# A change to a kernel

A Trainium2 kernel in raw Bass. Each change is traced through the code before it is run; then its result is given, and at the end why.

## The inputs

From the reference program:

~~~python
kernel_name = 'mk_cond_seq_d4_seqx_r8_7ae296'
~~~

The reference program's inputs, by name, type and shape:

~~~text
x: float32 [32, 128, 144]
cond_1152: float32 [32, 144]
L0_cond_g1: float32 [1]
L0_cond_g2: float32 [1]
L0_cond_qkv_w: float32 [432, 144]
L0_cond_qkv_b: float32 [432]
L0_cond_qg: float32 [1]
L0_cond_kg: float32 [1]
L0_cond_proj_w: float32 [144, 144]
L0_cond_proj_b: float32 [144]
L0_cond_fc1_w: float32 [576, 144]
L0_cond_fc1_b: float32 [576]
L0_cond_fc2_w: float32 [144, 576]
L0_cond_fc2_b: float32 [144]
L0_cond_ada_w: float32 [864, 144]
L0_cond_ada_b: float32 [864]
L1_cond_w_qkv: float32 [144, 432]
L1_cond_b_qkv: float32 [432]
L1_cond_w_proj: float32 [144, 144]
L1_cond_b_proj: float32 [144]
L1_cond_w_fc1: float32 [144, 576]
L1_cond_b_fc1: float32 [576]
L1_cond_w_fc2: float32 [576, 144]
L1_cond_b_fc2: float32 [144]
L1_cond_w_ada: float32 [144, 864]
L1_cond_b_ada: float32 [864]
L2_cond_qkv_w: float32 [144, 432]
L2_cond_qkv_b: float32 [432]
L2_cond_out_w: float32 [144, 144]
L2_cond_out_b: float32 [144]
L2_cond_w1: float32 [144, 576]
L2_cond_b1: float32 [576]
L2_cond_w2: float32 [576, 144]
L2_cond_b2: float32 [144]
L2_cond_ada_w: float32 [144, 864]
L2_cond_ada_b: float32 [864]
L3_cond_qkv_w: float32 [144, 432]
L3_cond_qkv_b: float32 [432]
L3_cond_proj_w: float32 [144, 144]
L3_cond_proj_b: float32 [144]
L3_cond_fc1_w: float32 [144, 576]
L3_cond_fc1_b: float32 [576]
L3_cond_fc2_w: float32 [576, 144]
L3_cond_fc2_b: float32 [144]
L3_cond_ada_w: float32 [144, 864]
L3_cond_ada_b: float32 [864]
~~~

## The kernel

This version passes the check below. Parts that the changes do not touch are left out, as marked.

~~~python
from contextlib import ExitStack
import concourse.bass as bass
from concourse import mybir
F32 = mybir.dt.float32
BF16 = mybir.dt.bfloat16
ALU = mybir.AluOpType
ACT = mybir.ActivationFunctionType
AX_X = mybir.AxisListType.X
LAYERS = 4
FLOW = "aaat"
KINDS = "a" * LAYERS
SEQS, TOK, DIM = 32, 128, 144
# ... lines 13 to 24 left out
QKM = 96
QKT = 2 * DIM // QKM
# ... lines 27 to 54 left out
def ok(g):
    return 0 <= g < NG
def flow_is(g, flow):
    return ok(g) and flow_of(g) == flow
def normed_heads(g):
    return ok(g) and layer_of(g) == 0
USES = {
    "T2_0": ("lin", 1, "h2_ready", 3), "OD2": ("lin", 0, "oT_ready", 2), "T2_1": ("lin", 0, "h2_ready", 7),
    "V0": ("lin", 1, "v_ready", 0), "V1": ("lin", 1, "v_ready", 1),
    "OD3": ("lin", 0, "oT_ready", 3), "mT2": ("lin", 1, "mT_copied", 2),
    "F0": ("lin", 0, "gelu_ready", 0), "F1": ("lin", 1, "gelu_ready", 1),
    "F2": ("lin", 0, "gelu_ready", 2), "F3": ("lin", 1, "gelu_ready", 3), "F4": ("lin", 0, "gelu_ready", 4),
    "PJ1": ("lin", 1, "proj_gated", 1), "mT3": ("lin", 0, "mT_copied", 3),
    "M0": ("lin", 1, "mlp_gated", 0), "OD0": ("lin", 0, "oT_ready", 0),
    "T1_0": ("lin", 1, "h1_ready", 3), "T1_1": ("lin", 0, "h1_ready", 7), "mT0": ("lin", 0, "mT_copied", 0),
    "OD1": ("lin", 1, "oT_ready", 1), "M1": ("lin", 0, "mlp_gated", 1),
    "PJ0": ("lin", 1, "proj_gated", 0), "mT1": ("lin", 0, "mT_copied", 1),
    "N": ("score", 1, "norm_max", 0),
}
for _i in range(STEPS):
    USES[f"S{_i}"] = ("score", _i % 2, "max_done", _i)
for _T in range(QKT):
    USES[f"Q{_T}"] = ("score", 0, "qk_taken", _T)
    USES[f"X{_T}"] = ("score", (0, 1, 1)[_T], "qk_scaled", _T)
BANK = {name: use[:2] for name, use in USES.items()}
def uses_of(g):
    J, L, M, P, Q = g + 1, g + 2, g + 3, g - 1, g - 2
    scores = {pair: [(f"S{2 * pair}", of), (f"S{2 * pair + 1}", of)] for pair, of in
              ((0, J), (1, J), (2, J), (3, J), (4, J), (5, g), (6, g), (7, g))}
    t, late = flow_is(J, "t"), normed_heads(L)
    order = [("T2_0", Q), ("OD2", P), ("Q1", L), ("T2_1", Q)]
    order += scores[5] + ([("V1", g)] if flow_is(g, "a") else []) + ([("V0", J)] if t else [])
    order += [("Q2", L), ("OD3", P), ("mT2", g)] + ([("V1", J)] if t else [])
    order += [("F0", Q), ("F1", Q)] + scores[6] + [("F2", Q), ("F3", Q)] + scores[7] + [("F4", Q)]
# ... lines 89 to 95 stand in the diff
USE_BEFORE = {}
_last = {}
for _use in [use for g in BODIES for use in uses_of(g)]:
    USE_BEFORE[_use] = _last.get(BANK[_use[0]])
    _last[BANK[_use[0]]] = _use
W_QK, W_V, W_F1 = 0, 2 * DIM, 3 * DIM
W_COLS = 3 * DIM + HIDDEN
ONES = 8
CONSTS = 4 + 1 + QKM // HEADS + 2 + 1 + 1
MASKS = 6 + 2 + 3
PER_GROUP = {
    "exp_table": 1, "gelu_table": 1,
    "n1_stats": GB, "n1_aggr": GB, "n1_var": 3, "n1_rstd": 1, "n1_ready": GB + 1,
    "n2_stats": GB, "n2_aggr": GB, "n2_var": 3, "n2_rstd": 1, "n2_ready": GB + 1,
    "h1_parts": 4, "h2_parts": 4,
    "t1_done": 2, "t2_done": 2,
    "h1_ready": 8, "h2_ready": 8,
    "qk_done": QKT, "qk_taken": QKT, "qk_high": QKT, "qk_mid": QKT, "qk_low": QKT,
    "v_done": 2, "v_ready": 2,
    "score_done": STEPS, "max_done": STEPS, "max_high": GB, "max_low": GB,
    "mT_done": GB, "mT_copied": GB,
    "st_done": STEPS, "exp_done": STEPS, "pv_done": STEPS,
    "o_copied": GB, "o_tok_done": GB, "o_recip": GB, "o_normed": GB, "o_flip_done": GB, "oT_ready": GB,
    "proj_done": 2, "proj_gated": 2, "x_attn": 2,
    "fc1_done": FCT, "gelu_ready": FCT, "fc2_done": 2, "mlp_gated": 2, "x_mlp": 2,
    "mods1": 2, "mods2": 2,
    "v_mixed": 4, "ordered_q": PIECES // 2, "ordered_q_late": PIECES // 2, "ordered_k": PIECES,
    "qk_rest": QKT, "qk_sq": QKT, "norm_done": 1, "norm_max": 1, "norm_ln": 1, "norm_exp": 1, "norm_y2": 1, "norm_t": 1,
    "norm_y": 1, "spread_done": QKT, "qk_scaled": QKT,
# ... lines 125 to 131 left out
def blocks_kernel(nc, t, out):
    ctx = ExitStack()
    with ctx:
# ... lines 135 to 164 left out
        part_high = sb("part_high", [QKM, QKT, GT], BF16)
        part_mid = sb("part_mid", [QKM, QKT, GT], BF16)
        part_low = sb("part_low", [QKM, QKT, GT], BF16)
        qk_rest = sb("qk_rest", [QKM, QKT, GT])
# ... lines 169 to 188 left out
        gated = [sb(f"gated{i}", [128, 2, 2 * DIM]) for i in range(2)]
        gelu = sb("gelu", [128, FCT, GT])
        pick = sb("pick", [QKM, QKT, 2 * HEADS])
# ... lines 192 to 194 left out
        n0 = QKT * GT
        qk_raw = norm_room[0:QKM, 0:n0].rearrange("p (t n) -> p t n", t=QKT)
# ... lines 197 to 237 left out
        S = {name: ctx.enter_context(nc.semaphore(name)) for name in [*PER_GROUP, *PER_GROUP_DMA]}
# ... lines 239 to 242 left out
        def need(eng, name, g, k):
            unit, n = (1, PER_GROUP[name]) if name in PER_GROUP else (16, PER_GROUP_DMA[name])
            if name in TOKEN_ONLY:
                g = g - FIRST_TOKEN_GROUP
            value = unit * (n * g + k + 1)
            if value > 0 and g < NG:
                eng.wait_ge(S[name], value)
# ... lines 250 to 254 left out
        def pair_of(g, h):
            at = first_seq(g) + 2 * h
            return x[:, at:at + 2, :].rearrange("p b n -> p (b n)")
# ... lines 258 to 275 left out
        def _(eng):
# ... lines 277 to 295 left out
            def load_gates(g, w):
                if not ok(g):
                    return
                need(eng, ("proj_gated", "mlp_gated")[w], g - 1, 1)
                at = first_seq(g)
                src = gates_dram[layer_of(g), w, at:at + GB].rearrange("b n -> (b n)")
                eng.dma_start(gates[:, w, :, :].rearrange("p b n -> p (b n)"), src.partition_broadcast(128))\
                   .then_inc(S[f"gates{w}_loaded"], 16)
            def store_parts(L):
                if not ok(L):
                    return
                for i, (part, ready) in enumerate(((part_high, "qk_high"), (part_mid, "qk_mid"),
                                                   (part_low, "qk_low"))):
                    need(eng, ready, L, QKT - 1)
                    if i == 0:
                        need(eng, "stack_loaded", L - 2, STACK_LOADS - 1)
                    for s, T, p0, p1 in ((0, 0, 0, QKM), (0, 1, 0, DIM - QKM), (1, 1, DIM - QKM, QKM), (1, 2, 0, QKM)):
                        copies = (Q_PARTS, K_PARTS)[s]
                        at = [c for c in range(len(copies)) if copies[c] == i]
                        step = (at[1] - at[0] if len(at) > 1 else 1) * DIM
                        r = at[0] * DIM + T * QKM + p0 - s * DIM
                        rows = stack_dram[L % 2][s].rearrange("r h n -> (r h) n")
                        if len(at) == 1:
                            eng.dma_start(rows[r:r + p1 - p0, :], part[p0:p1, T, :]).then_inc(S["parts_stored"], 16)
                        else:
                            dst = bass.AP(rows.tensor, rows.offset + r * GT,
                                          [[GT, p1 - p0], [step * GT, len(at)], [1, GT]])
                            src = part[p0:p1, T, :].rearrange("p (o n) -> p o n", o=1)\
                                .broadcast_to([p1 - p0, len(at), GT])
                            eng.dma_start(dst, src).then_inc(S["parts_stored"], 16)
# ... lines 326 to 366 left out
                need(eng, "v_stored", J, GB - 1)
                need(eng, "v_mixed", J - 1, 3)
                eng.dma_start(v_mix[:, :, :].rearrange("p (f b) n -> p f (b n)", f=2),
                              v_dram.rearrange("f h t d -> f (h t d)").rearrange("f (r c) -> r f c", r=128))\
                   .then_inc(S["v_loaded"], 16)
            def load_max(g, b):
                if not flow_is(g, "a"):
                    return
                need(eng, "mT_copied", g, b)
                if b == 0:
                    need(eng, "stack_loaded", g, STACK_LOADS - 1)
                for f in range(2):
                    at = f * HALF
                    row = f * HALF + MAX_ROW
                    eng.dma_start(stack[g % 2][0][row:row + 2, :].rearrange("r (h n) -> r h n", n=GT)
                                  [:, :, b * TOK:(b + 1) * TOK], max_T[at:at + HEADS, b, :]).then_inc(S[f"m_loaded{b}"], 16)
            def store_out(g):
                if not ok(g) or layer_of(g) < LAYERS - 1:
                    return
                need(eng, "x_mlp", g, 1)
                at = first_seq(g)
                eng.dma_start(out[at:at + GB].rearrange("b t d -> t b d"), x[:, at:at + GB, :])\
                   .then_inc(setup["out"], 16)
            eng.wait_ge(setup["pads"], 64)
            eng.wait_ge(setup["mods_done"], LAYERS)
            def body(g):
                J, L = g + 1, g + 2
                if L in (FIRST_TOKEN_GROUP, FIRST_TOKEN_GROUP + 1):
# ... lines 395 to 401 stand in the diff
                store_out(g - 3)
# ... lines 403 to 411 stand in the diff
            eng.wait_ge(setup["out"], 16 * GROUPS)
        @block.gpsimd
        def _(eng):
            eng.memset(ident[:, :], 0.0).then_inc(setup["const"], 1)
            eng.memset(pick[:, :, :], 0.0).then_inc(setup["const"], 1)
            eng.memset(spread[:, :], 0.0).then_inc(setup["const"], 1)
            eng.memset(neg_half[:, :], -0.5).then_inc(setup["const"], 1)
            eng.wait_ge(setup["const"], 4)
            eng.affine_select(out=ident[:, :], in_=ident[:, :], compare_op=ALU.not_equal, fill=1.0,
                              base=0, pattern=[[-1, 128]], channel_multiplier=1).then_inc(setup["const"], 1)
            heads = pick[:, :, :].rearrange("p t (s h) -> p t s h", s=2)
            for a in range(QKM // HEADS):
                eng.affine_select(out=heads, in_=heads, compare_op=ALU.not_equal, fill=1.0, base=-a * HEADS,
                                  pattern=[[0, QKT], [0, 2], [-1, HEADS]], channel_multiplier=1)\
                   .then_inc(setup["const"], 1)
                eng.wait_ge(setup["const"], 6 + a)
            eng.affine_select(out=heads[:, :, 0, :], in_=heads[:, :, 0, :], compare_op=ALU.is_ge, fill=0.0,
                              base=DIM - 1, pattern=[[-QKM, QKT], [0, HEADS]], channel_multiplier=-1)\
               .then_inc(setup["const"], 1)
            eng.affine_select(out=heads[:, :, 1, :], in_=heads[:, :, 1, :], compare_op=ALU.is_ge, fill=0.0,
                              base=-DIM, pattern=[[QKM, QKT], [0, HEADS]], channel_multiplier=1)\
               .then_inc(setup["const"], 1)
            rows = spread[:, :].rearrange("m (s d h) -> m s d h", s=2, d=HD)
            eng.affine_select(out=rows, in_=rows, compare_op=ALU.not_equal, fill=1.0, base=0,
                              pattern=[[-HEADS, 2], [0, HD], [-1, HEADS]], channel_multiplier=1)\
               .then_inc(setup["const"], 1)
            eng.tensor_copy(ident_b[:, :], ident[:, :]).then_inc(setup["const"], 1)
# ... lines 439 to 473 left out
            def add_mlp(g, h):
# ... lines 475 to 477 left out
                eng.tensor_tensor(pair_of(g, h), pair_of(g, h), gated[1][:, h, :], ALU.add).then_inc(S["x_mlp"], 1)
# ... lines 479 to 495 left out
            def body(g):
                J, L, M, P, Q = g + 1, g + 2, g + 3, g - 1, g - 2
                if not normed_heads(L):
                    low(L, 1)
                    low(L, 2)
                mods_of(P, 1)
                mods_of(M, 0)
                order_keys(J, 0)
                rstd_of(M, 0)
                order_keys(J, 1)
                add_mlp(Q, 0)
                rstd_of(P, 1)
                order_keys(J, 2)
                order_keys(J, 3)
                add_mlp(Q, 1)
                if normed_heads(L):
                    for T in range(QKT):
                        low(L, T)
                if not normed_heads(M):
                    low(M, 0)
# ... lines 516 to 518 left out
        def _(eng):
# ... lines 520 to 573 left out
            def exponentials(g, pair):
                if not ok(g):
                    return
                for i in (2 * pair, 2 * pair + 1):
                    need(eng, "st_done", g, i)
                    if i >= PBUFS:
                        need(eng, "pv_done", g, i - PBUFS)
                    else:
                        need(eng, "pv_done", g - 1, i - PBUFS + STEPS)
                    eng.activation(probs[:, i % PBUFS, :], st_bank[i % 2][:, :], ACT.Exp, scale=float(HD) ** -0.5)\
                       .then_inc(S["exp_done"], 1)
            def square(L, T):
                need(eng, "qk_taken", L, T)
                if T == 0:
                    need(eng, "qk_low", L - 1, QKT - 1)
                eng.activation(qk_sq[:, T, :], qk_raw[:, T, :], ACT.Square).then_inc(S["qk_sq"], 1)
# ... lines 590 to 596 left out
            def high(L, T):
# ... lines 598 to 601 left out
                if normed_heads(L):
                    need(eng, "qk_scaled", L, T)
                    src = qk_raw[:, T, :]
                else:
                    need(eng, "qk_done", L, T)
                    src = bank_of(f"Q{T}")[0:QKM, :]
# ... lines 608 to 630 left out
            def order_queries(g, b):
                if not flow_is(g, "t"):
                    return
                need(eng, "stack_loaded", g, STACK_LOADS - 1)
                if b == 2:
                    need(eng, "st_done", g - 2, STEPS - 1)
                for k in (2 * b, 2 * b + 1):
                    out_piece, in_piece = piece_of(g, 0, k)
                    eng.activation(out_piece, in_piece, ACT.Copy).then_inc(S["ordered_q_late"], 1)
            def copy_max(g, b):
                if not ok(g):
                    return
                need(eng, "mT_done", g, b)
                if g and flow_of(g - 1) == "a":
                    need(eng, f"m_loaded{b}", g - 1, 1)
                else:
                    need(eng, "st_done", g - 1, (b + 1) * CHUNKS - 1)
                n = HALF + HEADS
                eng.activation(max_T[0:n, b, :], bank_of(f"mT{b}").bitcast(BF16)[0:n, 0:TOK], ACT.Copy)\
                   .then_inc(S["mT_copied"], 1)
# ... lines 651 to 668 left out
            def gelus(g, tiles):
                if not ok(g):
                    return
                need(eng, "fc2_done", g - 1, 1)
                for T in tiles:
                    need(eng, "fc1_done", g, T)
                    m = FCM[T]
                    eng.activation(gelu[0:m, T, :], bank_of(f"F{T}")[0:m, :], GELU[layer_of(g)])\
                       .then_inc(S["gelu_ready"], 1)
            eng.wait_ge(setup["gates_stored"], 16)
            eng.wait_ge(setup["ones"], ONES)
            eng.wait_ge(setup["const"], CONSTS)
            eng.wait_ge(setup["masks"], MASKS)
            def body(g):
                J, L, M, P, Q = g + 1, g + 2, g + 3, g - 1, g - 2
                late, early = normed_heads(L), not normed_heads(L)
                exponentials(g, 0)
                copy_o(P, 3)
                copy_oT(P, 2)
                mixed_values(g, 0)
                if early:
                    high(L, 1)
                modulated(Q, 1, 0)
                exponentials(g, 1)
                mixed_values(g, 1)
                modulated(Q, 1, 1)
                if flow_is(g, "a"):
                    values(g, 1)
                if flow_is(J, "t"):
                    values(J, 0)
                copy_oT(P, 3)
                copy_max(g, 2)
                if early:
                    high(L, 2)
# ... lines 703 to 716 stand in the diff
                    first_use("exp_table", Q, ACT.Exp)
                exponentials(g, 3)
                if late:
                    norm_root(L)
                copy_max(g, 3)
                exponentials(g, 4)
                copy_oT(g, 0)
                copy_o(g, 1)
                modulated(M, 0, 0)
                exponentials(g, 5)
# ... lines 727 to 738 stand in the diff
                exponentials(g, 7)
                if late:
                    high(L, 2)
                if not normed_heads(M):
                    high(M, 0)
                copy_max(J, 1)
            for g in BODIES:
                body(g)
        @block.vector
        def _(eng):
            eng.memset(stage_room[:, :], 0.0).then_inc(setup["stage_clear"], 1)
            for l in range(LAYERS):
                eng.memset(w_o_rem[l][:, :], 0.0).then_inc(setup["stage_clear"], 1)
            eng.memset(oT_rem[0:O_ROW, :], 0.0).then_inc(setup["ones"], 1)
            for buf in (*h1T_rem, h2T_rem, oT_rem[O_ROW:128]):
                eng.memset(buf[:, :], 1.0).then_inc(setup["ones"], 1)
            eng.memset(gelu[64:128, FCT - 1, :], 1.0).then_inc(setup["ones"], 1)
            eng.memset(table_use[:, :], 0.0).then_inc(setup["ones"], 1)
            eng.memset(v_aug[:, :, :, :], 1.0).then_inc(setup["ones"], 1)
            eng.wait_ge(setup["c_exp"], 2)
            eng.tensor_scalar(c_exp[:, 1, :], c_exp[:, 0, :], 1.0, None, ALU.add).then_inc(setup["silu"], 1)
            eng.tensor_scalar(c_exp_rem[:, 1, :], c_exp_rem[:, 0, :], 1.0, None, ALU.add).then_inc(setup["silu"], 1)
            eng.memset(silu_rem[:, :], 1.0).then_inc(setup["silu"], 1)
            eng.wait_ge(setup["silu"], 3)
            eng.reciprocal(c_exp[:, 0, :], c_exp[:, 1, :]).then_inc(setup["silu"], 1)
            eng.reciprocal(c_exp_rem[:, 0, :], c_exp_rem[:, 1, :]).then_inc(setup["silu"], 1)
            eng.wait_ge(setup["silu"], 5)
            eng.tensor_tensor(silu[:, :], cT[:, :], c_exp[:, 0, :], ALU.mult).then_inc(setup["silu"], 1)
# ... lines 767 to 777 left out
            def statistics(g, i):
                if not ok(g):
                    return
                pre = ("n1", "n2")[i]
                if i == 0:
                    need(eng, "x_mlp", g - GROUPS, 1)
                else:
                    need(eng, "x_attn", g, 1)
                need(eng, pre + "_ready", g - 1, GB - 1)
                for b in range(GB):
                    eng.bn_stats(stats[i][:, b, :], rows_of(g, b)).then_inc(S[pre + "_stats"], 1)
                need(eng, pre + "_stats", g, GB - 1)
                for b in range(GB):
                    eng.bn_aggr(moments[i][:, b, :], stats[i][:, b, :]).then_inc(S[pre + "_aggr"], 1)
                need(eng, pre + "_aggr", g, GB - 1)
                if layer_of(g) == 0:
                    eng.tensor_tensor(mean_sq[i][:, 0, :], moments[i][:, :, 0], moments[i][:, :, 0], ALU.mult)\
                       .then_inc(S[pre + "_var"], 1)
                    need(eng, pre + "_var", g, 0)
                    eng.tensor_tensor(mean_sq[i][:, 1, :], mean_sq[i][:, 0, :], moments[i][:, :, 1], ALU.add)\
                       .then_inc(S[pre + "_var"], 1)
                    need(eng, pre + "_var", g, 1)
                    eng.tensor_scalar(var[i][:, :], mean_sq[i][:, 1, :], float(DIM), 1e-24, ALU.mult, ALU.max)\
                       .then_inc(S[pre + "_var"], 1)
                else:
                    eng.tensor_scalar(var[i][:, :], moments[i][:, :, 1], 1e-6, None, ALU.add)\
                       .then_inc(S[pre + "_var"], 3)
            def normalise(g, i):
                if not ok(g):
                    return
                pre = ("n1", "n2")[i]
                need(eng, pre + "_rstd", g, 0)
                need(eng, ("t1_done", "t2_done")[i], g - 1, 1)
                for b in range(GB):
                    if layer_of(g) == 0:
                        ins = eng.tensor_scalar(normed[i][:, b, :], rows_of(g, b), rstd[i][:, b:b + 1], None, ALU.mult)
                    else:
                        ins = eng.tensor_scalar(normed[i][:, b, :], rows_of(g, b), moments[i][:, b, 0:1], rstd[i][:, b:b + 1],
                                                ALU.subtract, ALU.mult)
                    ins.then_inc(S[pre + "_ready"], 1)
                need(eng, pre + "_ready", g, GB - 1)
                eng.tensor_copy(normed_last[i][:, :, :].rearrange("p b (o n) -> p b o n", n=REM),
                                normed[i][:, :, 128:DIM].rearrange("p b (o n) -> p b o n", o=1)
                                .broadcast_to([128, GB, COPIES, REM])).then_inc(S[pre + "_ready"], 1)
# ... lines 822 to 824 left out
                done = ("h1_parts", "h2_parts")[i]
                rem = (h1T_rem[g % H1_BUFS], h2T_rem)[i]
                need(eng, ("h1_ready", "h2_ready")[i], g, 5)
                if i == 0:
                    need(eng, "v_done", g - H1_BUFS, 1)
                else:
                    need(eng, "fc1_done", g - 1, FCT - 1)
                eng.tensor_copy(rem[0:BIAS_ROW, :], hT_last[i][0:BIAS_ROW, :])
                eng.tensor_copy(rem[MID_ROW:REM_ROWS, :], hT_last[i][MID_ROW:REM_ROWS, :]).then_inc(S[done], 1)
                need(eng, done, g, 0)
                if i == 0:
                    need(eng, *(("h2_parts", g - 5, 3) if ok(g - 5) else ("h1_parts", g - 1, 3)))
                else:
                    need(eng, *(("h1_parts", g + 4, 3) if ok(g + 4) else ("h2_parts", g - 1, 3)))
                eng.tensor_tensor(h_rest[MID_ROW:REM_ROWS, :], hT_last[i][MID_ROW:REM_ROWS, :],
                                  rem[MID_ROW:REM_ROWS, :], ALU.subtract).then_inc(S[done], 1)
                need(eng, done, g, 1)
                eng.tensor_copy(rem[MID_ROW:REM_ROWS, :], h_rest[MID_ROW:REM_ROWS, :]).then_inc(S[done], 1)
                need(eng, done, g, 2)
                eng.tensor_tensor(rem[LOW_ROW:REM_ROWS, :], h_rest[LOW_ROW:REM_ROWS, :],
                                  rem[LOW_ROW:REM_ROWS, :], ALU.subtract).then_inc(S[done], 1)
            def raw(L, T):
                need(eng, "qk_done", L, T)
                need(eng, "qk_high", L - 1, T)
                need(eng, "qk_rest", L - 1, T)
                eng.tensor_copy(qk_raw[:, T, :], bank_of(f"Q{T}")[0:QKM, :]).then_inc(S["qk_taken"], 1)
            def norm_floor(L):
                need(eng, "norm_done", L, 0)
# ... lines 853 to 862 stand in the diff
                   .then_inc(S["norm_t"], 1)
                need(eng, "norm_t", L, 0)
                need(eng, "spread_done", L - 1, QKT - 1)
                eng.scalar_tensor_tensor(out=norm_y[:, 1, :], in0=norm_t[:, 0, :], scalar=1.5,
                                         in1=norm_y[:, 0, :], op0=ALU.add, op1=ALU.mult)\
                   .then_inc(S["norm_y"], 1)
            def fit(L, T):
                need(eng, "spread_done", L, T)
                need(eng, "qk_sq", L, T)
                eng.tensor_tensor(qk_raw[:, T, :], qk_raw[:, T, :], bank_of(f"X{T}")[0:QKM, :], ALU.mult)\
                   .then_inc(S["qk_scaled"], 1)
            def mid(L, T):
                if not ok(L):
                    return
                need(eng, "qk_high", L, T)
                if T == 0:
                    need(eng, "qk_low", L - 1, QKT - 1)
                if normed_heads(L):
                    need(eng, "norm_done", L, 0)
                    eng.tensor_tensor(qk_rest[:, T, :], qk_raw[:, T, :], part_high[:, T, :], ALU.subtract)\
                       .then_inc(S["qk_rest"], 1)
                else:
                    eng.tensor_tensor(qk_rest[:, T, :], bank_of(f"Q{T}")[0:QKM, :],
                                      part_high[:, T, :], ALU.subtract).then_inc(S["qk_taken"], 1)
                need(eng, "qk_rest" if normed_heads(L) else "qk_taken", L, T)
                if T == 0:
                    need(eng, "parts_stored", L - 1, LAST_STORE)
                eng.tensor_copy(part_mid[:, T, :], qk_rest[:, T, :]).then_inc(S["qk_mid"], 1)
            def mid_or_raw(L, T):
                if normed_heads(L):
                    raw(L, T)
                else:
                    mid(L, T)
            def maxima_of(g, pair):
                if not ok(g):
                    return
                for i in (2 * pair, 2 * pair + 1):
                    b, c = place_of(i)
                    need(eng, "score_done", g, i)
                    if c == 0:
                        need(eng, "max_low", g - 1, b)
                    eng.tensor_reduce(maxima[:, b, CH * c:CH * c + CH],
                                      bank_of(f"S{i}")[:, :].rearrange("p (h k) -> p h k", h=CH), AX_X, ALU.max)\
                       .then_inc(S["max_done"], 1)
# ... lines 907 to 917 left out
            def divide(g, b):
                if not ok(g):
                    return
                need(eng, "o_tok_done", g, b)
                o = o_bank[b % 2][:, :].rearrange("p (h r) -> p h r", r=32)
                before = (g, b - 2) if b >= 2 else (g - 1, b + 2)
                need(eng, "o_normed", *before)
                need(eng, "o_flip_done", *before)
                eng.reciprocal(o_recip[:, b % 2, :].rearrange("p (h r) -> p h r", r=1), o[:, :, HD:HD + 1])\
                   .then_inc(S["o_recip"], 1)
                need(eng, "o_recip", g, b)
                eng.tensor_tensor(o_tok[:, b % 2, :].rearrange("p (h d) -> p h d", d=HD), o[:, :, 0:HD],
                                  o_recip[:, b % 2, :].rearrange("p (h r) -> p h r", r=1)
                                  .broadcast_to([128, HEADS, HD]), ALU.mult).then_inc(S["o_normed"], 1)
            def order_queries(g, b):
                if not flow_is(g, "t"):
                    return
                need(eng, "stack_loaded", g, STACK_LOADS - 1)
                if b == 0:
                    need(eng, "st_done", g - 2, STEPS - 1)
                for k in (2 * b, 2 * b + 1):
                    eng.tensor_copy(*piece_of(g, 0, k)).then_inc(S["ordered_q"], 1)
            def residual(g, h, which):
                if not ok(g):
                    return
                done, gated_name, x_name, use = (
                    ("proj_done", "proj_gated", "x_attn", "PJ"), ("fc2_done", "mlp_gated", "x_mlp", "M"))[which]
                need(eng, done, g, h)
                if h == 0:
                    need(eng, f"gates{which}_loaded", g, 0)
                need(eng, x_name, g - 1, h)
                if which == 0:
                    need(eng, "x_mlp", g - GROUPS, h)
                    need(eng, "n1_ready", g, GB - 1)
                else:
                    need(eng, "n2_ready", g, GB - 1)
# ... lines 954 to 963 stand in the diff
                eng.wait_ge(setup[f"staged{l}"], 48)
                if l:
                    eng.wait_ge(setup["split"], 7 * l)
                eng.tensor_copy(w_parts[:, 0, :], w_stage[l]).then_inc(setup["split"], 1)
                eng.wait_ge(setup["split"], 7 * l + 1)
                eng.tensor_tensor(w_rest, w_stage[l], w_parts[:, 0, :], ALU.subtract).then_inc(setup["split"], 1)
                eng.tensor_scalar(w_h_rem[l][:, :], w_parts[:, 0, :], part_of[:, 0:1], None, ALU.mult)\
                   .then_inc(setup["split"], 1)
                eng.wait_ge(setup["split"], 7 * l + 3)
                eng.tensor_copy(w_parts[:, 1, :], w_rest).then_inc(setup["split"], 1)
                eng.wait_ge(setup["split"], 7 * l + 4)
                eng.tensor_tensor(w_rest, w_rest, w_parts[:, 1, :], ALU.subtract).then_inc(setup["split"], 1)
                eng.scalar_tensor_tensor(out=w_h_rem[l][:, :], in0=w_parts[:, 1, :], scalar=part_of[:, 1:2],
                                         in1=w_h_rem[l][:, :], op0=ALU.mult, op1=ALU.add)\
                   .then_inc(setup["split"], 1)
                eng.wait_ge(setup["split"], 7 * l + 6)
                eng.scalar_tensor_tensor(out=w_h_rem[l][:, :], in0=w_rest, scalar=part_of[:, 2:3],
                                         in1=w_h_rem[l][:, :], op0=ALU.mult, op1=ALU.add)\
                   .then_inc(setup["split"], 1)
                eng.wait_ge(setup["mods_done"], l + 1)
                for main, n, bank in ((mod_main, 128, mod_banks[l][0][:, 0:128]),
                                      (mod_last, REM, mod_banks[l][0][0:REM, 128:256])):
                    v = bank.rearrange("p (i w b) -> p i w b", i=2, w=2)
                    d = main[:, l, :, :].rearrange("p (i w) b -> p i w b", w=2)
                    eng.tensor_copy(d[:, :, 0, :], v[:, :, 0, :])
                    if l:
                        ins = eng.tensor_scalar(d[:, :, 1, :], v[:, :, 1, :], 1.0, None, ALU.add)
                    else:
                        eng.tensor_scalar(d[:, 0, 1, :], v[:, 0, 1, :], 1.0, gain[0:n, 0:1], ALU.add, ALU.mult)
                        ins = eng.tensor_scalar(d[:, 1, 1, :], v[:, 1, 1, :], 1.0, gain[0:n, 1:2], ALU.add, ALU.mult)
                    ins.then_inc(setup["mods_kept"], 1)
            eng.wait_ge(setup["mods_done"], LAYERS + 1)
            eng.tensor_copy(mod_rem[:, :, :, :].rearrange("p l i b -> p (l i b)"), lin[0][0:REM_ROWS, :])\
               .then_inc(setup["mods_kept"], 1)
            eng.wait_ge(setup["mods_kept"], 2 * LAYERS + 1)
            eng.wait_ge(setup["pads"], 64)
            def body(g):
                J, L, M, P, Q = g + 1, g + 2, g + 3, g - 1, g - 2
# ... lines 1002 to 1010 stand in the diff
                order_queries(J, 0)
                maxima_of(g, 6)
                statistics(M, 0)
                maxima_of(g, 7)
                split_max(g, 3)
# ... lines 1016 to 1051 stand in the diff
        def _(eng):
            turn = iter([use for g in BODIES for use in uses_of(g)])
            def take(use, g):
                assert next(turn) == (use, g), (use, g)
                before = USE_BEFORE[use, g]
                if before is not None:
                    _, _, name, k = USES[before[0]]
                    need(eng, name, before[1], k)
                return bank_of(use)
            eng.wait_ge(setup["silu"], 7)
            for l in range(LAYERS):
                eng.wait_ge(setup[f"ada{l}"], 32)
                shifts, rows = mod_banks[l]
                for j, k in enumerate((0, 1, 3, 4)):
                    for m, c0, c1 in ((128, 0, k * DIM), (REM, 128, k * DIM + 128)):
                        o = shifts[0:m, c0 + j * SEQS:c0 + (j + 1) * SEQS]
                        eng.matmul(o, w_ada[l][:, c1:c1 + m], silu[:, :], start=True, stop=False)
                        eng.matmul(o, w_ada_rem[l][:, c1:c1 + m], silu_rem[:, :], start=False, stop=True)
                for w in range(2):
                    o = rows[0:SEQS, w * DIM:(w + 1) * DIM]
                    c1 = (2 + 3 * w) * DIM
                    eng.matmul(o, silu[:, :], w_ada[l][:, c1:c1 + DIM], start=True, stop=False)
                    ins = eng.matmul(o, silu_rem[:, :], w_ada_rem[l][:, c1:c1 + DIM], start=False, stop=True)
                ins.then_inc(setup["mods_done"], 1)
            eng.wait_ge(setup["mods_kept"], 2 * LAYERS)
            eng.matmul(lin[0][0:REM_ROWS, :], copier[:, :], mod_last[:, :, :, :].rearrange("p l i b -> p (l i b)"),
                       start=True, stop=True).then_inc(setup["mods_done"], 1)
            def flip_rows(g, i, h):
# ... lines 1080 to 1089 left out
            def queries_keys(L, T):
# ... lines 1091 to 1095 left out
                bank = take(f"Q{T}", L)[0:QKM, :]
# ... lines 1097 to 1100 left out
            def head_norms(L):
                bank = take("N", L)
                for T in range(QKT):
                    need(eng, "qk_sq", L, T)
                    ins = eng.matmul(bank[0:2 * HEADS, :], pick[:, T, :], qk_sq[:, T, :], start=T == 0, stop=T == QKT - 1)
# ... lines 1106 to 1120 left out
            def scores(g, pair):
# ... lines 1122 to 1138 left out
            def flip_max(g, b):
                if not ok(g):
                    return
                need(eng, "max_low", g, b)
                n = HALF + HEADS
                eng.transpose(take(f"mT{b}", g).bitcast(BF16)[0:n, 0:TOK], max_parts[:, b, 0:n], ident_b[:, :])\
                   .then_inc(S["mT_done"], 1)
# ... lines 1146 to 1237 left out
            def down(g, h):
                if not ok(g):
                    return
                bank = take(f"M{h}", g)
# ... lines 1242 to 1258 left out
            def body(g):
                J, L, M, P, Q = g + 1, g + 2, g + 3, g - 1, g - 2
                late, tokens = normed_heads(L), flow_is(J, "t")
                shifted_scores(g, 0)
                weighted_values(P, 7)
                flip_rows(Q, 1, 0)
                flip_o(P, 2)
                queries_keys(L, 1)
                flip_rows(Q, 1, 1)
                shifted_scores(g, 1)
                weighted_values(g, 0)
                scores(g, 5)
                o_to_tokens(P, 3)
# ... lines 1272 to 1276 left out
                flip_o(P, 3)
                flip_max(g, 2)
# ... lines 1279 to 1282 left out
                up(Q, (0, 1))
                scores(g, 6)
                shifted_scores(g, 3)
                weighted_values(g, 2)
                up(Q, (2,))
                up(Q, (3,))
                scores(g, 7)
                up(Q, (4,))
                if late:
                    head_norms(L)
                project(P, 1)
                scores(J, 0)
                o_to_tokens(g, 0)
                flip_max(g, 3)
                down(Q, 0)
                shifted_scores(g, 4)
                weighted_values(g, 3)
                scores(J, 1)
                flip_o(g, 0)
                flip_rows(M, 0, 0)
                shifted_scores(g, 5)
                weighted_values(g, 4)
                flip_rows(M, 0, 1)
                scores(J, 2)
                o_to_tokens(g, 1)
                if flow_is(J, "a"):
                    values(J, 0)
                if late:
# ... lines 1311 to 1320 stand in the diff
                down(Q, 1)
                shifted_scores(g, 7)
                weighted_values(g, 6)
                if late:
                    spread_norms(L, 2)
                queries_keys(M, 0)
                project(g, 0)
                o_to_tokens(g, 2)
                scores(J, 4)
                flip_max(J, 1)
            for g in BODIES:
                if g == 0:
                    eng.wait_ge(setup["weights"], 16 * 5 * (LAYERS - 1))
                    eng.wait_ge(setup["split"], 7 * LAYERS)
                body(g)
def kernel(**inputs):
    import numpy as np
    import concourse.bacc as bacc
    from concourse.bass_utils import run_bass_kernel_spmd
    names = {
        0: ("qkv_w", "qkv_b", "proj_w", "proj_b", "fc1_w", "fc1_b", "fc2_w", "fc2_b", "ada_w", "ada_b"),
        1: ("w_qkv", "b_qkv", "w_proj", "b_proj", "w_fc1", "b_fc1", "w_fc2", "b_fc2", "w_ada", "b_ada"),
        2: ("qkv_w", "qkv_b", "out_w", "out_b", "w1", "b1", "w2", "b2", "ada_w", "ada_b"),
        3: ("qkv_w", "qkv_b", "proj_w", "proj_b", "fc1_w", "fc1_b", "fc2_w", "fc2_b", "ada_w", "ada_b"),
    }
    mine = ("qkv_w", "qkv_b", "o_w", "o_b", "f1_w", "f1_b", "f2_w", "f2_b", "ada_w", "ada_b")
    arrays = {"x": inputs["x"], "cT": np.asarray(inputs["cond_1152"]).T}
    part_of = np.zeros((128, 3), np.float32)
# ... lines 1349 to 1376 left out
~~~

## The check

Each version is built for the chip and then run in the instruction-level simulator with its race detector on. The run must end, and the outputs must be finite and agree with the reference within bounds. A version can fail by a data race, a semaphore race, a deadlock, NaN or inf, wrong values, a read of memory that it has not written, or a refusal by the build. The simulator fills memory that was never written with NaN and refuses most reads of bytes that still belong to an earlier tile.

## Change 1, to the kernel above

~~~diff
--- before.py
+++ after.py
@@ -89,7 +89,7 @@
     order += ([("N", L)] if late else []) + [("PJ1", P)] + scores[0] + [("mT3", g)]
     order += [("M0", Q)] + scores[1] + [("OD0", g), ("T1_0", M)]
     order += [("T1_1", M)] + scores[2] + ([] if t else [("V0", J)]) + ([("X0", L), ("X1", L)] if late else [])
-    order += ([] if late else scores[3]) + [("mT0", J), ("OD1", g)] + (scores[3] if late else [])
+    order += [("mT0", J)] + ([] if late else scores[3]) + [("OD1", g)] + (scores[3] if late else [])
     order += [("M1", Q)] + ([("X2", L)] if late else []) + [("Q0", M), ("PJ0", g)] + scores[4] + [("mT1", J)]
     return [(name, of) for name, of in order if ok(of)]
 BODIES = range(-3, NG + 3)
@@ -395,7 +395,6 @@
                     mask_on(L)
                 load_max(g, 2)
                 store_values(J)
-                load_gates(g - 2, 1)
                 if not normed_heads(L):
                     store_parts(L)
                 load_max(g, 3)
@@ -403,9 +402,10 @@
                 load_gates(g, 0)
                 load_values(J)
                 load_max(J, 0)
+                load_max(J, 1)
+                load_gates(g - 1, 1)
                 if normed_heads(L):
                     store_parts(L)
-                load_max(J, 1)
                 load_stack(L)
             for g in BODIES:
                 body(g)
@@ -703,14 +703,15 @@
                 exponentials(g, 2)
                 if flow_is(J, "t"):
                     values(J, 1)
-                if late:
-                    for T in range(QKT):
-                        square(L, T)
                 if ok(Q):
                     first_use("gelu_table", Q, GELU[layer_of(Q)])
                 gelus(Q, (0, 1))
                 copy_o(g, 0)
-                gelus(Q, (2, 3, 4))
+                gelus(Q, (2,))
+                if late:
+                    for T in range(QKT):
+                        square(L, T)
+                gelus(Q, (3, 4))
                 if late:
                     norm_log(L)
                 if ok(Q):
@@ -727,12 +728,12 @@
                 modulated(M, 0, 1)
                 if flow_is(J, "a"):
                     values(J, 0)
+                order_queries(J, 2)
+                copy_max(J, 0)
+                exponentials(g, 6)
                 if late:
                     high(L, 0)
                     high(L, 1)
-                order_queries(J, 2)
-                exponentials(g, 6)
-                copy_max(J, 0)
                 copy_oT(g, 1)
                 copy_o(g, 2)
                 order_queries(J, 3)
@@ -853,10 +854,11 @@
                 need(eng, "norm_y", L - 1, 0)
                 eng.tensor_scalar(norm2, bank_of("N")[0:2 * HEADS, :], 1e-24, None, ALU.max)\
                    .then_inc(S["norm_max"], 1)
-            def newton(L):
+            def newton_square(L):
                 need(eng, "norm_exp", L, 0)
                 eng.tensor_tensor(norm_t[:, 1, :], norm_y[:, 0, :], norm_y[:, 0, :], ALU.mult)\
                    .then_inc(S["norm_y2"], 1)
+            def newton(L):
                 need(eng, "norm_y2", L, 0)
                 eng.scalar_tensor_tensor(out=norm_t[:, 0, :], in0=norm_t[:, 1, :], scalar=-0.5,
                                          in1=norm2, op0=ALU.mult, op1=ALU.mult)\
@@ -954,10 +956,11 @@
                 eng.tensor_tensor(gated[which][:, h, :], bank_of(f"{use}{h}")[:, 0:2 * DIM],
                                   gates[:, which, 2 * h:2 * h + 2, :].rearrange("p b n -> p (b n)"), ALU.mult)\
                    .then_inc(S[gated_name], 1)
-                if which == 1:
-                    return
-                need(eng, gated_name, g, h)
-                eng.tensor_tensor(pair_of(g, h), pair_of(g, h), gated[0][:, h, :], ALU.add).then_inc(S[x_name], 1)
+            def add_attention(g, h):
+                if not ok(g):
+                    return
+                need(eng, "proj_gated", g, h)
+                eng.tensor_tensor(pair_of(g, h), pair_of(g, h), gated[0][:, h, :], ALU.add).then_inc(S["x_attn"], 1)
             eng.wait_ge(setup["x"], 64)
             eng.wait_ge(setup["part_of"], 16)
             for l in range(LAYERS):
@@ -1002,9 +1005,11 @@
                 late = normed_heads(L)
                 if ok(L):
                     mid_or_raw(L, 1)
+                if normed_heads(J) and late:
+                    mid(J, 2)
                 maxima_of(g, 5)
+                divide(P, 3)
                 split_max(g, 2)
-                divide(P, 3)
                 last_parts(Q, 1)
                 if ok(L):
                     mid_or_raw(L, 2)
@@ -1016,36 +1021,50 @@
                 if late:
                     norm_floor(L)
                 residual(P, 1, 0)
+                add_attention(P, 1)
                 maxima_of(J, 0)
                 divide(g, 0)
                 normalise(M, 0)
                 order_queries(J, 1)
                 residual(Q, 0, 1)
                 if late:
+                    newton_square(L)
+                maxima_of(J, 1)
+                if late:
                     newton(L)
-                maxima_of(J, 1)
                 split_max(J, 0)
-                statistics(P, 1)
+                if not late:
+                    statistics(P, 1)
                 maxima_of(J, 2)
                 divide(g, 1)
                 if late:
                     fit(L, 0)
                     fit(L, 1)
+                    statistics(P, 1)
                 maxima_of(J, 3)
+                if late:
+                    normalise(P, 1)
                 last_parts(M, 0)
                 residual(Q, 1, 1)
+                if late:
+                    mid(L, 0)
+                    fit(L, 2)
+                    if normed_heads(M):
+                        raw(M, 0)
                 split_max(J, 1)
-                normalise(P, 1)
-                if late:
-                    mid(L, 0)
+                if not late:
+                    normalise(P, 1)
+                if late and not normed_heads(M):
                     mid(L, 1)
-                    fit(L, 2)
                     mid(L, 2)
-                if ok(M):
+                if ok(M) and not (late and normed_heads(M)):
                     mid_or_raw(M, 0)
                 residual(g, 0, 0)
                 divide(g, 2)
+                add_attention(g, 0)
                 maxima_of(J, 4)
+                if late and normed_heads(M):
+                    mid(L, 1)
             for g in BODIES:
                 body(g)
         @block.tensor
@@ -1311,10 +1330,10 @@
                     spread_norms(L, 0)
                     spread_norms(L, 1)
                 shifted_scores(g, 6)
+                flip_max(J, 0)
                 if not late:
                     scores(J, 3)
                 weighted_values(g, 5)
-                flip_max(J, 0)
                 flip_o(g, 1)
                 if late:
                     scores(J, 3)
~~~

### Trace

1. The hunks in order.
 - `uses_of`: for a non-late body `mT0` moves ahead of `scores[3]`.
 - DMA queue: `load_gates(g-2,1)` becomes `load_gates(g-1,1)` later in the body; `load_max(J,1)` moves ahead of the normed `store_parts(L)`.
 - ScalarE: the squares move between gelu tiles 2 and 3; `copy_max(J,0)` and `exponentials(g,6)` move ahead of `high(L,0)` and `high(L,1)`.
 - VectorE: `newton` is split; the attention add leaves `residual` for `add_attention`; `divide(P,3)` precedes `split_max(g,2)`; `mid`, `fit`, `raw`, `statistics` and `normalise` of late bodies are reordered.
 - TensorE: `flip_max(J,0)` moves directly behind `shifted_scores(g,6)`.

2. Does the table match the tensor stream, given `assert next(turn) == (use, g)`? Non-late: `flip_max(J,0)`, `scores(J,3)`, `flip_o(g,1)` against mT0, S6, S7, OD1. Late: mT0, OD1, S6, S7 on both sides. mT0 is in lin 0, S6/S7 in score 0/1, OD1 in lin 1, so no bank's own sequence changes and `USE_BEFORE` is unaltered. The assertion holds.

3. Can the earlier flip deadlock? It waits `max_low` (J,0), whose input is `split_max(J,0)`, after `maxima_of(J,1)`. That needs S0 to S3 of J, issued earlier on TensorE. Its bank waits `h1_ready` (M,7), from ScalarE's `modulated(M,0,1)`, earlier than `copy_max(J,0)`. ScalarE's `copy_max(J,0)` now precedes `exponentials(g,6)`; the flip sits behind `shifted_scores(g,6)`, which needs earlier exponentials, and ahead of `weighted_values(g,5)`. `exponentials(g,6)` needs st 12 and 13 and an older pv; the value of `PBUFS` is left out, but a pv as new as 10 would be the only risk, and once `copy_max` has finished, TensorE is already past the flip and can go on to it. No cycle.

4. Gates. `load_gates(P,1)` waits `need(eng, ("proj_gated", "mlp_gated")[w], g - 1, 1)`, which is `mlp_gated` (Q,1), from `residual(Q,1,1)` in the same body. For g=1 it loads group 0 with no effective wait; at g=NG it loads NG-1, and the reader is in body NG+1. The last reader of group Q's gates has completed before group P's overwrite them, and only one DMA is in flight on `gates1_loaded`, since that residual ran behind the wait for group Q. This matters because the Trainium skill says that two DMAs in flight on one semaphore can satisfy an intermediate count early. `residual(Q,1,1)` waits on `down(Q,1)`, which needs neither the normed `store_parts(L)` behind this load nor this body's stack. It closes.

5. `load_max(J,1)` now holds back the normed `store_parts(L)`. It waits `mT_copied` (J,1), the end of ScalarE's body, hence `flip_max(J,1)` behind `scores(J,4)`. S8 takes the bank after Q0 of M (`qk_taken` M,0), S9 after X2 (`qk_scaled` L,2). Both come from VectorE's `raw(M,0)` and `fit(L,2)`. Those need `qk_high` (L,0), `spread_done` (L,2) and `parts_stored` of J, stored in the previous sync body. The stack of L is first used by scores in body g+1. No wait runs back to this store.

6. Split residual. `add_attention` waits `need(eng, "proj_gated", g, h)` before reading `gated[0][:, h, :]`. The next overwrite of that half waits `need(eng, x_name, g - 1, h)`, the `x_attn` it increments. The order over bodies is (P,1), then (g,0): counts 2P+2, 2g+1, strictly ascending. `statistics(P,1)` waits `x_attn` (P,1), issued above it. The reads of x by `normalise(g,0)` are behind the residual's `n1_ready`. Both operands are SBUF tensors as in the removed instruction.

7. `newton_square` waits `norm_exp`, and `newton` waits `norm_y2`. Between them stands `maxima_of(J,1)`, needing S2 and S3, issued by TensorE before `spread_norms(L,0)`. `norm2` is next written by a later `norm_floor`. It closes.

8. Run the mids by hand. g=-3: late is false and M=0, so `mid_or_raw(0,0)` is raw. g=-2: L=0, M=1 normed: `mid(0,0)`, `fit(0,2)`, `raw(1,0)`, end `mid(0,1)`. g=-1: L=1, J=0: `raw(1,1)`, `mid(0,2)`, `raw(1,2)`. With eight groups per layer (SEQS 32 and four sequences a group, `GB` read off the `o_bank` and `maxima` indexing), g=5 has L=7, M=8: `mid(6,2)` early, then `mid(7,0)`, `fit(7,2)`, `mid(7,1)`, `mid(7,2)`, `mid(8,0)`. g=6 is not late, so no extra mid. Each (L,T) occurs once and in ascending order, so `qk_rest` and `qk_mid` counts hold.

9. Is `qk_raw` overwritten too early? `raw(M,T)` waits `qk_high` and `qk_rest` of (L,T). `raw(M,0)` follows `mid(L,0)`; `raw(M,1)` follows the end-of-body `mid(L,1)`; `raw(M,2)` follows `mid(L,2)` in the next body. All these mids precede on VectorE, and each has itself waited `qk_high` (L,T), so neither race nor self-deadlock.

10. Does `low(L,2)`, at the end of GPSIMD's body g, now wait into VectorE's body g+1? The `low` lines are left out; its input is `qk_mid` (L,2). VectorE reaches that mid after `raw(M,1)`, needing `queries_keys(M,1)` on TensorE in body g+1. Ahead of that are `shifted_scores(g+1,0)`, whose stack and first maxima were loaded before the blocked store (`load_max(J,0)` precedes `store_parts(L)`), `weighted_values(g,7)`, whose `exponentials(g,7)` are in ScalarE's body g, `flip_rows` of group P, normalised in body g, and `flip_o(g,2)`, divided in body g. None needs GPSIMD's body g+1 or the blocked store. Q1's bank waits max_done 8, issued at the end of VectorE's body g. The chain ends.

11. `square(L,0)` waits `qk_low` (J,2). By step 10 that follows `mid(J,2)`, near the start of VectorE's body g, before `maxima_of(g,5)`. At that point ScalarE has already issued gelu tile 2, so F4 can take lin 0. `head_norms` waits `qk_sq`, which the squares supply, and `norm_log` comes later. Closed.

12. May ScalarE overwrite `part_high[:, 2, :]` under the delayed `mid(J,2)`? The waits inside `high` at the omitted lines are unseen, but the normed path prints `need(eng, "qk_scaled", L, T)`. `fit(L,2)` is behind `mid(J,2)` on VectorE, and that mid's `qk_rest` wait completes before its copy and so before the fit. For T=1, `qk_scaled` (L,1) comes from body g, while `mid(J,1)` ended body g-1. Group 8 has all mids of 7 in body 5; `high(8,1)` needs Q1's bank, behind `maxima_of(J,4)`, after those mids.

13. Late `statistics(P,1)` waits behind the fits; TensorE reaches both spreads without n2 of P. `normalise(P,1)` needs `rstd_of(P,1)` on GPSIMD, preceded by `add_mlp(Q,0)`, whose `residual(Q,0,1)` ran earlier. `add_mlp(Q,1)` stands behind the rstd, so `residual(Q,1,1)` after normalise is no cycle. `divide(P,3)` needs `o_to_tokens(P,3)`, before `flip_max(g,2)` on TensorE.

14. Nothing found fails. The riskiest access is the delayed `mid(J,2)`, read against the next group's `raw(L,2)` and `high(L,2)`; `need(eng, "qk_rest", L - 1, T)` and `need(eng, "qk_scaled", L, T)` close it. Remaining doubt lies in omitted waits and aliases of `norm_room`. The forecast is a pass.

Verdict before the run: it passes the check (chance of passing: 85 in 100).

### Result

The version deadlocked.

~~~text
DeadlockException: Deadlock detected!
simulate(): machine quiescent with 5 timeline(s) still parked — deadlock:
  Core 0: ACT waits for SP, SP waits for ACT.
  Core 0: ACT is stuck at I-3224 (EventSemaphore, just before kernel.py:608): parts_stored (Sem165) is 1344 and must be >= 1536. SP I-334 (DMACopy, kernel.py:325) would add 16, but comes 4 instructions after I-328, where SP is stuck; 299 more instructions would add to it.
  Core 0: SP is stuck at I-328 (DMACopy, kernel.py:381): mT_copied (Sem130) is 25 and must be >= 26. ACT I-3228 (Activation, kernel.py:649) would add 1, but comes 3 instructions after I-3224, where ACT is stuck; 102 more instructions would add to it.
  Core 0: PE is stuck at I-16135 (EventSemaphore, just before kernel.py:1153): qk_taken (Sem119) is 24 and must be >= 25. DVE I-8688 (TensorTensor, kernel.py:887) would add 1, but comes 1 instruction after I-8687, where DVE is stuck; 71 more instructions would add to it.
  Core 0: DVE is stuck at I-8687 (EventSemaphore, just before kernel.py:887): qk_high (Sem120) is 24 and must be >= 25. ACT I-3225 (Activation, kernel.py:608) would add 1, but comes 1 instruction after I-3224, where ACT is stuck; 71 more instructions would add to it.
  Core 0: PL is stuck at I-1561 (EventSemaphore, just before kernel.py:485): qk_mid (Sem121) is 24 and must be >= 25. DVE I-8691 (TensorCopy, kernel.py:892) would add 1, but comes 3 instructions after I-8687, where DVE is stuck; 71 more instructions would add to it.
~~~

## Trying a fix

SP waits for `mT_copied` 26 = 4*6+1+1, which is `load_max(6, 1)` in body g=5. ACT waits for `parts_stored` 1536 = 16*12*8, all twelve stores of each of groups 0 to 7; 1344 covers groups 0 to 6. ScalarE ends that body with `high(8, 0)` and then `copy_max(6, 1)`. The change put `load_max(J, 1)` ahead of the normed `store_parts(7)`, so each waits for the other. PE, DVE and PL wait behind `high(8, 0)`. The repair must store group 7 first in this body. Swapping the two ScalarE calls would not do: `flip_max(6, 1)` follows S8, whose bank needs `qk_taken` (8,0), hence `high(8, 0)`. Other late bodies have no `high(M, 0)` there, so they keep the earlier load.

~~~diff
--- before.py
+++ after.py
@@ -403,8 +403,11 @@
                 load_values(J)
                 load_max(J, 0)
-                load_max(J, 1)
+                if not normed_heads(L) or normed_heads(g + 3):
+                    load_max(J, 1)
                 load_gates(g - 1, 1)
                 if normed_heads(L):
                     store_parts(L)
+                    if not normed_heads(g + 3):
+                        load_max(J, 1)
                 load_stack(L)
             for g in BODIES:
~~~

At g=5 `store_parts(7)` now needs only the parts of group 7, all of whose mids precede `mid(8, 0)`, and `load_gates(4, 1)`, whose residual also precedes it. The store frees `high(8, 0)`, then `copy_max(6, 1)` and its load. Each load still happens once per group. Bodies before this one keep the order that already ran. The remaining risk is a fault in the later non-late bodies or the token layer, which the deadlock hid. Chance of passing: 82 in 100.

The patched version passed the check.

The run confirms that the cycle is gone in the simulator; the patched version was not run on a chip. The patch cures the fault. It gives up the earlier `load_max(J, 1)` in body g=5 alone, where it again waits behind the store. One word of the forecast is false: the store needs not "only the parts of group 7" and the gates, but also `need(eng, "stack_loaded", L - 2, STACK_LOADS - 1)`, here group 5's stack, loaded in an earlier body. On its in-order queue the store also stands behind `load_max(6, 0)`, whose `copy_max(6, 0)` ScalarE issues ahead of `high(8, 0)`.

## Why change 1 failed

The rule is that of a single buffer: `part_high` holds one group's parts, so `high` for the next group must wait until the previous group has been stored. Before the change, the normed store stood ahead of `load_max(J, 1)` in every body, so no body's normed store waited for `copy_max(J, 1)` at the end of ScalarE's same body.

A chip would be expected to hang too (not run): in-order queues hold mutual waits, and the Trainium skill on debugging hangs lists unsatisfiable semaphore waits as a cause.

The trace in hindsight. Step 5 went wrong. It identified `mT_copied` (J,1) as "the end of ScalarE's body", yet never examined the instruction directly ahead of `copy_max(J, 1)`, and closed with "No wait runs back to this store."

It also took `qk_taken` (M,0) to come from `raw(M,0)`, which is true only for a normed M. Step 8 had already listed g=5 with `mid(8,0)`, but the case was not carried back to the store. There `qk_taken` comes from `mid`, behind `need(eng, "qk_high", L, T)`.

The wait inside `high` is in lines left out, but `mid` prints the matching rule for its own buffer: `need(eng, "parts_stored", L - 1, LAST_STORE)`. Step 5 applied that rule to the stores of J and not to those of L, the very store being delayed. Step 10's chain is for a normed M and does not arise at g=5, where `mid(7,2)` stands in VectorE's own body 5, ahead of `mid(8,0)`.

To carry over. When a change moves a wait on another engine's late signal ahead of a store on an in-order queue, check whether anything that the signal depends on waits for that store, such as an overwrite of the stored buffer, and repeat the check in the body where the kind of group changes.
